# A change to a kernel

A Trainium2 kernel in raw Bass. Each change is traced through the code before it is run; then its result is given, and at the end why.

## The inputs

From the reference program:

~~~python
kernel_name = 'mk_xattn_ffn_d2_seqx_r8_9a0997'
~~~

The reference program's inputs, by name, type and shape:

~~~text
x: float32 [8, 256, 128]
ctx_1024: float32 [8, 256, 128]
L0_xattn_wq: float32 [128, 128]
L0_xattn_bq: float32 [128]
L0_xattn_wk: float32 [128, 128]
L0_xattn_bk: float32 [128]
L0_xattn_wv: float32 [128, 128]
L0_xattn_bv: float32 [128]
L0_xattn_wo: float32 [128, 128]
L0_xattn_bo: float32 [128]
L0_ffn_w1: float32 [512, 128]
L0_ffn_conv_w: float32 [512, 1, 3]
L0_ffn_conv_b: float32 [512]
L0_ffn_w2: float32 [128, 512]
L1_xattn_Wq: float32 [128, 1024]
L1_xattn_bq: float32 [1024]
L1_xattn_Wk: float32 [128, 1024]
L1_xattn_bk: float32 [1024]
L1_xattn_Wv: float32 [128, 1024]
L1_xattn_bv: float32 [1024]
L1_xattn_Wo: float32 [1024, 128]
L1_xattn_bo: float32 [128]
L1_ffn_gate_kernel: float32 [128, 16]
L1_ffn_gate_bias: float32 [16]
L1_ffn_w_gate: float32 [16, 128, 64]
L1_ffn_w_up: float32 [16, 128, 64]
L1_ffn_w_down: float32 [16, 64, 128]
L1_ffn_sw_gate: float32 [128, 128]
L1_ffn_sw_up: float32 [128, 128]
L1_ffn_sw_down: float32 [128, 128]
~~~

## The kernel

This version passes the check below. Parts that the changes do not touch are left out, as marked.

~~~python
from contextlib import ExitStack
import numpy as np
import concourse.bass as bass
from concourse import mybir
F32 = mybir.dt.float32
BF16 = mybir.dt.bfloat16
ALU = mybir.AluOpType
ACT = mybir.ActivationFunctionType
AX = mybir.AxisListType
P = 128
B, S = 8, 256
T = S // P
H0, D0 = 16, 8
WIN = 64
NB = S // WIN
KEYS = 2 * WIN
QT = 32
KT = WIN + QT
HG = 4
PARTS = 3
SLOT = {1: 0, 0: 1, 2: 2}
# ... lines 22 to 27 stand in the diff
BSTEP = P + 2 * B
E, M1 = 16, 64
EC = E * M1 // P
MC = EC + 1
RING = 3
AHEAD = 5
TOPK, GROUPS, TOPG, GSCALE = 4, 4, 2, 2.5
EG = E // GROUPS
LN_EPS, Q_EPS = 1e-5, 1e-5
MAGIC = 1.5 * 2.0 ** 23
MASKED = -1e30
GONE = -1e30
PICKED = -2e30
SCALE0 = float(D0) ** -0.5
# ... lines 42 to 51 stand in the diff
         "q2_big": T, "q2_int": T, "f_ps": T, "x2": T, "x2res": 1,
         "g_ps": 1, "g_sb": 1, "p_ps": 4, "p_sb": 4, "m_ps": 1, "m_sb": 1,
         "x3T_ps": 1, "x3T_sb": 1, "a_ps": 1, "x3": T, "x4T_ps": 1, "x4T_sb": 1,
         "lg_ps": 1, "lg_th": 1, "gate": 21, "cT_ps": 1, "cT_sb": 1,
         "gu_ps": MC, "cb_ps": EC // 2, "cb_sb": EC // 2, "g_silu": MC, "m_b": MC, "m_c": EC, "y_ps": 1, "out_sb": 1}
for _p in ("l1", "l2", "l3", "l4"):
    COUNT.update({_p + "_st": T, _p + "_mv": T, _p + "_ve": 1, _p + "_rs": 1, _p + "_xn": T})
def layers_kernel(nc, a, out):
    ctx = ExitStack()
    with ctx:
        def sb(name, shape, dt=F32):
            return ctx.enter_context(nc.sbuf_tensor(name, shape, dt))
        def ps(name, shape, dt=F32):
            return ctx.enter_context(nc.psum_tensor(name, shape, dt))
        sem = {n: ctx.enter_context(nc.semaphore(n)) for n in COUNT}
# ... lines 67 to 78 left out
        s_pad = ctx.enter_context(nc.semaphore("s_pad"))
        s_ones = ctx.enter_context(nc.semaphore("s_ones"))
        qd = nc.dram_tensor("qd", (PARTS * D0, H0, S), BF16, kind="Internal").ap()
        kd = nc.dram_tensor("kd", (PARTS * D0, H0, WIN + S), BF16, kind="Internal").ap()
        def have(eng, name, b, k=None):
            n = COUNT[name]
            if isinstance(b, int):
                if b >= 0:
                    eng.wait_ge(sem[name], b * n + (n if k is None else k + 1))
            else:
                eng.wait_ge(sem[name], b * n + (n if k is None else k + 1))
# ... lines 90 to 104 left out
        AT, BV = sb("AT", [P, H1, P]), sb("BV", [P, H1, P])
        csum = sb("csum", [P, (2 * H1 - 1) * B])
# ... lines 107 to 112 left out
        ident, identb, ones = sb("ident", [P, P]), sb("identb", [P, P], BF16), sb("ones", [P, P])
        mask_s = sb("mask_s", [P, T, KT], BF16)
        mask_t = sb("mask_t", [P, 2, WIN], BF16)
        denom = sb("denom", [P, HG, HG * D0])
# ... lines 117 to 121 left out
        ctxT = sb("ctxT_s", [P, WIN + S])
        ctx_all = sb("ctx_all", [P, B, S])
        xn = {p: sb(p + "_xn_s", [P, T, P]) for p in ("l1", "l2", "l3", "l4")}
        lst = {p: sb(p + "_st_s", [P, T, 6]) for p in xn}
        lmv = {p: sb(p + "_mv_s", [P, T, 2]) for p in xn}
        lve = {p: sb(p + "_ve_s", [P, T]) for p in xn}
        lrs = {p: sb(p + "_rs_s", [P, T]) for p in xn}
        xnT = sb("xnT", [P, S])
# ... lines 130 to 137 stand in the diff
        PT = sb("PT", [P, 2, H0, WIN])
        rden = sb("rden_s", [P, S])
        oT = sb("oT", [P, S])
        x1, x1k = sb("x1_s", [P, T, P]), sb("x1k_s", [P, T, P])
        am1, cl1, rc1, s1, iv1 = (sb(n, [P, T]) for n in ("am1", "cl1", "rc1", "s1", "iv1"))
        big1 = sb("big1", [P, T, P])
# ... lines 144 to 156 left out
        GK, Z = sb("GK", [P, H1 * D1]), sb("Z_s", [P, C1, P])
        WkT = sb("WkT_s", [P, H1 * D1])
# ... lines 159 to 171 left out
        cparts = sb("cparts", [P, T, PARTS, 32], BF16)
# ... lines 173 to 177 left out
        A = [ps(f"A{i}", [P, 512]) for i in range(2)]
        O = ps("O", [P, 2, S])
        F = [ps(f"F{i}", [P, 512]) for i in range(2)]
        MB = [ps(f"M{i}", [P, 512]) for i in range(3)]
        R = [MB[0], MB[1], F[0]]
# ... lines 183 to 186 left out
        def proj_bank(b):
            return A[1] if isinstance(b, int) and b == 0 else MB[1]
# ... lines 189 to 201 left out
        FILLS = ["mhalf", "eps", "pad", "ident", "identb", "mask_s", "mask_t", "K_empty", "V", "denom", "ones",
                 "cparts"] + ["denom_own"] * HG + ["pick"]
        CONSTS = ["ident", "identb"] + ["mask_s"] * 10 + ["mask_t"] * 3 + ["pick"] * PARTS
        def load(eng, group, tensors):
            for t_, n in tensors:
                eng.dma_start(t_[tuple([slice(None)] * len(t_.shape))], a[n]).then_inc(loaded[group], 16)
# ... lines 208 to 220 stand in the diff
        SV_BKD = SV_WQ + 3
        SV_DIAG = SV_BKD + 5
        SV_ABS = SV_DIAG + 2
        SV_SUMS = SV_ABS + 1
        SV_SCALES = SV_SUMS + 2
        SA_FREE, SA_AT = 1 + 6, 1 + 10
        @block.sync
        def _(sp):
            def load_x(b):
                have(sp, "xres", b - 1)
                have(sp, "l1_xn", b - 1)
                sp.dma_start(x_s[:, :, :], a["x"][b].rearrange("(t p) d -> p t d", p=P)).then_inc(sem["x_in"], 16)
            def load_ctxT(b):
                have(sp, "v_ps", b - 1)
                sp.dma_start(ctxT[:, WIN:], a["ctxT"][b]).then_inc(sem["ctxT_in"], 16)
            def load_ctx(b):
                have(sp, "g_ps", b - 1)
# ... lines 238 to 244 stand in the diff
                    have(sp, "qk_rows", b - 1)
                    have(sp, "qk_sb", b, 0)
                else:
                    have(sp, "split_mid" if part == 1 else "parts", b)
                sp.dma_start(qd[rows, :, :].rearrange("d h s -> (d h) s"), parts[:, part, 0, :])\
                    .then_inc(sem["low_kept" if part == 2 else "qk_kept"], 16)
                if part == 0:
                    have(sp, "qk_sb", b, 1)
                sp.dma_start(kd[rows, :, WIN:].rearrange("d h s -> (d h) s"), parts[:, part, 1, :])\
                    .then_inc(sem["low_kept" if part == 2 else "qk_kept"], 16)
            def spread_parts(b):
                for part in range(PARTS):
                    keep(b, part)
                have(sp, "st_ps", b - 1)
                have(sp, "qk_kept", b)
                spread_keys(sp, b, 0)
                spread_queries(sp, b, 0)
                have(sp, "low_kept", b)
                spread_queries(sp, b, 1)
                spread_keys(sp, b, 1)
# ... lines 265 to 271 stand in the diff
            load_x(0)
            load(sp, "l0", [(w0, "w0")])
            wait_made(sp, s_fill, FILLS, "pad")
            load_ctxT(0)
            load(sp, "l0", [(columns, "columns")])
            sp.dma_start(bo[:, :], a["bo"].partition_broadcast(P)).then_inc(loaded["l0"], 16)
            keep_pad()
            def iteration(t, nxt=True, nxt2=True, stage2=True):
                if nxt:
                    spread_parts(t + 1)
                if nxt2:
                    load_x(t + 2)
                    load_ctxT(t + 2)
                if nxt:
                    load_ctx(t + 1)
                if nxt:
                    spread_max(t + 1)
                if stage2:
                    store(t - 1)
# ... lines 291 to 305 stand in the diff
            sp.dma_start(bo1[:, :], a["bo1"].partition_broadcast(P)).then_inc(loaded["sums"], 16)
            sp.dma_start(ctx_all[:, :, :], a["ctxT"].rearrange("b p s -> p b s")).then_inc(loaded["sums"], 16)
            spread_max(0)
            spread_parts(1)
            load_x(2)
# ... lines 311 to 321 left out
            have(sp, "out_st", B - 1)
        @block.gpsimd
        def _(pool):
# ... lines 325 to 330 left out
            def make_idents():
                for m_, name in ((ident, "ident"), (identb, "identb")):
# ... lines 333 to 335 left out
            def make_masks():
                wait_made(pool, s_fill, FILLS, "mask_s")
                for j in range(P // QT):
                    m_ = mask_s[QT * j:QT * j + QT, :, :]
                    step(pool.affine_select(out=m_, in_=m_, compare_op=ALU.is_ge, fill=MASKED, base=0,
                                            pattern=[[0, T], [1, KT]], channel_multiplier=-1))
                    step(pool.affine_select(out=m_, in_=m_, compare_op=ALU.is_ge, fill=MASKED, base=WIN,
                                            pattern=[[0, T], [-1, KT]], channel_multiplier=1))
                    if QT * j < WIN:
                        m_ = mask_s[QT * j:QT * j + QT, 0, :]
                        step(pool.affine_select(out=m_, in_=m_, compare_op=ALU.is_ge, fill=MASKED, base=QT * j - WIN,
                                                pattern=[[1, KT]], channel_multiplier=0))
            def make_key_masks():
                wait_made(pool, s_fill, FILLS, "mask_t")
                step(pool.affine_select(out=mask_t[:, :, :], in_=mask_t[:, :, :], compare_op=ALU.is_ge, fill=MASKED,
                                        base=0, pattern=[[0, 2], [-1, WIN]], channel_multiplier=1))
                step(pool.affine_select(out=mask_t[:, :, :], in_=mask_t[:, :, :], compare_op=ALU.is_ge, fill=MASKED,
                                        base=WIN, pattern=[[0, 2], [1, WIN]], channel_multiplier=-1))
                step(pool.affine_select(out=mask_t[:, 0, :], in_=mask_t[:, 0, :], compare_op=ALU.is_ge, fill=MASKED,
                                        base=-WIN, pattern=[[0, WIN]], channel_multiplier=1))
            def make_pick():
                wait_made(pool, s_fill, FILLS, "pick")
                for k in range(PARTS):
# ... lines 359 to 368 left out
            def residual(b):
                have(pool, "x_in", b)
                have(pool, "x1", b - 1)
                pool.tensor_tensor(xres[:, :, :], x_s[:, :, :], bo[:, None, :].broadcast_to([P, T, P]), ALU.add)\
                    .then_inc(sem["xres"], 1)
            def split_rem(b):
                have(pool, "qk_sb", b)
# ... lines 376 to 380 left out
            def residual2(b):
                have(pool, "l3_xn", b)
                have(pool, "x3", b - 1)
                pool.tensor_tensor(x2res[:, :, :], x2[:, :, :], bo1[:, None, :].broadcast_to([P, T, P]), ALU.add)\
# ... lines 385 to 407 left out
            def own_biases():
                pool.wait_ge(s_fix, 3)
                pool.wait_ge(s_setv, SV_DIAG)
                pool.tensor_tensor(bown[:, :, :], brow[:, None, :].broadcast_to([P, B, P]),
                                   own[:, :, None].broadcast_to([P, B, P]), ALU.mult).then_inc(s_fixr, 1)
            def own_sums():
# ... lines 414 to 416 left out
                which = own[:, :, None].broadcast_to([P, B, P])
                pool.tensor_tensor(pown[:, :, :], psum_b[:, None, :].broadcast_to([P, B, P]), which, ALU.mult)\
# ... lines 419 to 444 left out
        def _(act):
            def front(b):
                have(act, "xnT_ps", b)
                have(act, "qk_ps", b - 1)
                nc.scalar.activation(xnT[:, :], front_bank(b)[:, 0:S], ACT.Copy).then_inc(sem["xnT_sb"], 1)
            def proj(b):
                have(act, "qk_ps", b)
                have(act, "qk_rows", b - 1)
                for high in (True, False):
                    for i, (bias, scale) in enumerate(((bqs[:, :], SCALE0), (bk, 1.0))):
                        nc.scalar.activation(parts[:, 0, i, :] if high else qk[:, i, :],
                                             proj_bank(b)[:, S * i:S * i + S],
                                             ACT.Identity, bias=bias, scale=scale).then_inc(sem["qk_sb"], 1)
            def split_mid(b):
                have(act, "split_r", b)
                nc.scalar.activation(parts[:, 1, :, :], rem[:, :, :], ACT.Copy).then_inc(sem["split_mid"], 1)
# ... lines 461 to 467 stand in the diff
            def ffn_in(b):
                have(act, "x1", b)
                have(act, "x2", b - 1)
                nc.scalar.activation(x1k[:, :, :], x1[:, :, :], ACT.Copy).then_inc(sem["x1_kept"], 1)
                have(act, "q1T_ps", b)
                have(act, "h_ps", b - 1)
                nc.scalar.activation(q1T[:, :], F[0][:, 0:P].bitcast(BF16), ACT.Copy).then_inc(sem["q1T_sb"], 1)
                have(act, "q1b_ps", b)
                have(act, "h_sb", b - 1)
                nc.scalar.activation(q1b[:, :], MB[1][:, 0:S], ACT.Copy).then_inc(sem["q1b_sb"], 1)
            def ffn_mid(b):
                for c in range(HC):
# ... lines 480 to 482 left out
                    nc.scalar.activation(hc[:, c, :], hs[:, c, 1:S + 1], ACT.Identity, bias=cb[:, c:c + 1],
                                         scale=cw[:, c, 1:2]).then_inc(sem["c_mid"], 1)
            def ffn_tanh(b, half):
                have(act, "c_all", b, 2 * half + 1)
                if half == 0:
                    have(act, "q2_int", b - 1)
                nc.scalar.activation(th[:, 2 * half:2 * half + 2, :], hc[:, 2 * half:2 * half + 2, :], ACT.Tanh, scale=0.5)\
                    .then_inc(sem["th"], 1)
            def ffn_out(b):
                have(act, "q2b_ps", b)
                have(act, "q2_big", b - 1)
                nc.scalar.activation(q2b[:, :], F[0][:, 0:S], ACT.Copy).then_inc(sem["q2b_sb"], 1)
            def gram(b):
                have(act, "g_ps", b)
                have(act, "p_ps", b - 1)
                nc.scalar.activation(G[:, :], F[0][:, 0:P], ACT.Copy).then_inc(sem["g_sb"], 1)
            def gram_values(b, k):
                have(act, "p_ps", b, k)
                have(act, "m_ps", b - 1)
                half = slice(4 * P * (k % 2), 4 * P * (k % 2) + 4 * P)
                dst = GK[:, half] if k < 2 else Z[:, :, :].rearrange("p c j -> p (c j)")[:, half]
                nc.scalar.activation(dst, F[1 - k % 2][:, :], ACT.Copy, scale=SCALE1 if k < 2 else 1.0)\
                    .then_inc(sem["p_sb"], 1)
            def attend(b):
                have(act, "x3T_ps", b)
                have(act, "a_ps", b - 1)
                nc.scalar.activation(x3T[:, :], MB[1][:, 0:S], ACT.Copy, bias=1.0).then_inc(sem["x3T_sb"], 1)
            def tokens4(b):
                have(act, "x4T_ps", b)
                have(act, "gu_ps", b - 1)
                nc.scalar.activation(x4T[:, :], MB[0][:, 0:S], ACT.Copy).then_inc(sem["x4T_sb"], 1)
# ... lines 514 to 522 left out
            def weights(b, k):
                have(act, "cb_ps", b, k)
                have(act, "m_c", b, 2 * k - 3) if k >= 2 else have(act, "m_c", b - 1)
                nc.scalar.activation(cbs[:, 2 * (k % 2):2 * (k % 2) + 2, :].rearrange("p c s -> p (c s)"), CB[k % 2], ACT.Copy)\
                    .then_inc(sem["cb_sb"], 1)
            def moe(b):
# ... lines 529 to 532 left out
                nc.scalar.activation(cT[:, :], MB[2][0:96, 0:P].bitcast(BF16), ACT.Copy).then_inc(sem["cT_sb"], 1)
                weights(b, 0)
                weights(b, 1)
                for c in range(AHEAD, MC):
                    experts(b, c)
                    if c in (AHEAD, AHEAD + 2):
                        weights(b, (c - AHEAD) // 2 + 2)
                nc.scalar.preload_act_table_set("exp_and_others")
            nc.scalar.preload_act_table_set("exp_and_others")
# ... lines 542 to 550 stand in the diff
            act.wait_ge(s_seta, 1)
            def setup(first, last):
                for k in range(2 * first, 2 * last):
                    r, odd = k // 2, k % 2
                    act.wait_ge(s_setp, (r + 2) % 4 + 1)
                    dst = (AT if r < 2 else BV)[:, 8 * (r % 2) + odd:8 * (r % 2) + 8:2, :]
                    nc.scalar.activation(dst, product_banks(r)[odd][:, :].rearrange("p (h j) -> p h j", j=P), ACT.Copy,
                                         scale=SCALE1 if k < 4 else 1.0).then_inc(s_seta, 1)
            def turned_keys():
                act.wait_ge(s_turn, 1)
                for half in range(2):
                    nc.scalar.activation(WkT[:, 4 * P * half:4 * P * half + 4 * P], product_banks(0)[half][:, :], ACT.Copy)\
                        .then_inc(s_seta, 1)
            def bias_row(i):
                act.wait_ge(s_rows, 1 + i)
                if i == 0:
                    nc.scalar.activation(arow[:, :], MB[1][:, 0:P], ACT.Copy, scale=SCALE1).then_inc(s_fix, 1)
                else:
                    nc.scalar.activation(brow[:, :], MB[1][:, 0:P], ACT.Copy).then_inc(s_fix, 1)
                    nc.scalar.activation(brow_n[:, :], MB[1][:, 0:P], ACT.Copy, scale=float(S)).then_inc(s_fix, 1)
            def sum_row(i):
                act.wait_ge(s_rows, 3 + i)
                nc.scalar.activation((usum, psum)[i][:, :], SUMS[i], ACT.Copy).then_inc(s_fix, 1)
            def iteration(t, stage1=True, stage2=True, nxt=True):
# ... lines 575 to 596 left out
                if stage1:
                    exps(t, 6, 2 * NB)
# ... lines 599 to 613 left out
                    experts(t - 1, 0)
                    experts(t - 1, 1)
                if stage2:
                    moe(t - 1)
            front(0)
            proj(0)
# ... lines 620 to 627 stand in the diff
            bias_row(1)
            front(1)
            proj(1)
            setup(1, 2)
            turned_keys()
            split_mid(1)
# ... lines 634 to 637 left out
            exps(0, 6, 2 * NB)
# ... lines 639 to 648 left out
        def _(pe):
# ... lines 650 to 655 left out
            def values_proj(b):
                have(pe, "ctxT_in", b)
                have(pe, "probs", b - 1)
                for n in range(NB):
                    last = pe.matmul(A[0][:, P * n:P * n + P], ctxT[:, WIN * n:WIN * n + KEYS], wv,
                                     start=True, stop=True)
# ... lines 662 to 711 stand in the diff
                if n == 0:
                    have(pe, "v_sb", b)
                    have(pe, "cb_sb", b - 2) if not isinstance(b, int) or b >= 2 else None
                    have(pe, "x1", b - 1)
                if n == 2:
                    have(pe, "cb_sb", b - 2) if not isinstance(b, int) or b >= 2 else None
                for what in range(first, last):
                    for h in range(HG):
                        for g in range(H0 // HG):
                            w = V[:, n, g, h, :] if what == 0 else denom[:, h, :]
                            c = 2 * WIN * what + WIN * (n % 2)
                            tile = pe.matmul(OV[n // 2][32 * g:32 * g + 32, c:c + WIN], w,
                                             PT[:, n % 2, HG * g + h, :], start=(h == 0), stop=(h == HG - 1),
                                             skip_group_check=True)
                if last == 2:
                    tile.then_inc(sem["pv_ps"], 1)
            def out_proj(b):
                have(pe, "o_div", b)
                for t in range(T):
                    last = pe.matmul(O[:, 0, P * t:P * t + P], oT[:, P * t:P * t + P], wo, start=True, stop=True)
                last.then_inc(sem["op_ps"], 1)
            def ffn_in(b):
# ... lines 734 to 736 left out
                for t in range(T):
                    last = pe.transpose(F[0][:, 0:P].bitcast(BF16)[:, P * t:P * t + P], int1[:, t, :], identb[:, :])
                last.then_inc(sem["q1T_ps"], 1)
                have(pe, "q1_inv", b)
                for t in range(T):
                    last = pe.matmul(MB[1][:, P * t:P * t + P], iv1[:, t:t + 1].broadcast_to([P, P]), ident[:, :],
# ... lines 743 to 761 left out
            def ffn_scale(b):
                have(pe, "q2_s", b)
                have(pe, "q2_max", b, 0)
                for t in range(T):
                    last = pe.matmul(F[0][:, P * t:P * t + P], s2[:, t:t + 1].broadcast_to([P, P]), ident[:, :],
                                     start=True, stop=True)
                last.then_inc(sem["q2b_ps"], 1)
            def ffn_down(b):
                have(pe, "q2_max", b)
                for t in range(T):
                    have(pe, "q2_int", b, t)
                    for c in range(HC):
                        last = pe.matmul(F[1][:, P * t:P * t + P], int2[:, c, P * t:P * t + P], w2q[:, P * c:P * c + P],
                                         start=(c == 0), stop=(c == HC - 1), skip_group_check=True)
                    last.then_inc(sem["f_ps"], 1)
            def gram(b):
                have(pe, "ctx_in", b)
# ... lines 779 to 783 left out
            def gram_values(b, k):
# ... lines 785 to 789 left out
                bank = F[1 - k % 2]
                if k < 2:
                    last = pe.matmul(bank[:, :], G[:, :], WkT[:, 4 * P * k:4 * P * k + 4 * P], start=True, stop=True)
                else:
                    for i in range(4):
                        for odd in range(2):
                            h = 8 * (k - 2) + 2 * i + odd
                            last = pe.matmul(bank[D1 * odd:D1 * odd + D1, P * i:P * i + P], GK[:, D1 * h:D1 * h + D1],
                                             BV[:, h, :], start=True, stop=True, skip_group_check=True)
                last.then_inc(sem["p_ps"], 1)
            def mix(b, first, last):
                if first == 0:
                    have(pe, "p_sb", b)
                    have(pe, "m_b", b - 1)
                for c in range(first, last):
# ... lines 805 to 810 left out
            def turn3(b):
                have(pe, "l3_xn", b)
                have(pe, "q1b_sb", b)
                have(pe, "qk_sb", b + 2) if not isinstance(b, int) or b < B - 2 else None
# ... lines 815 to 817 left out
            def attend(b):
                have(pe, "x3T_sb", b)
                have(pe, "m_sb", b)
                have(pe, "o_div", b + 1) if not isinstance(b, int) or b < B - 1 else None
# ... lines 822 to 834 left out
            def gate_up(b, c):
                if c == 1:
                    have(pe, "lg_th", b)
                if c >= RING:
                    have(pe, "m_b", b, c - RING)
                elif c == 2:
                    have(pe, "p_sb", b + 1) if not isinstance(b, int) or b < B - 1 else None
                bank = R[c % RING]
                pe.matmul(bank[:, 0:S], mg[:, c, :], x4T[:, :], start=True, stop=True)
                pe.matmul(bank[:, S:2 * S], mu[:, c, :], x4T[:, :], start=True, stop=True)\
                    .then_inc(sem["gu_ps"], 1)
            def turn_weights(b):
                have(pe, "gate", b)
                for t in range(T):
                    last = pe.transpose(MB[2][0:96, 0:P].bitcast(BF16)[:, P * t:P * t + P],
                                        cparts[:, t, :, :].rearrange("p k e -> p (k e)"), identb[:, :])
                last.then_inc(sem["cT_ps"], 1)
            def combine(b, k):
                if k == 0:
                    have(pe, "cT_sb", b)
                elif k == 1:
                    have(pe, "x1", b + 1) if not isinstance(b, int) or b < B - 1 else None
# ... lines 857 to 862 left out
            def down(b, c):
                if c < EC:
                    have(pe, "m_c", b, c)
                else:
                    have(pe, "m_b", b)
                for t in range(T):
                    last = pe.matmul(Y[:, P * t:P * t + P], inter[:, c, P * t:P * t + P], md[:, c, :],
                                     start=(c == 0 and t == 0), stop=(c == MC - 1), skip_group_check=True)
# ... lines 871 to 904 stand in the diff
                    max_rows(rows)
                down(b, 7)
                down(b, 8)
            def setup_bo():
                pe.matmul(O[:, 0, 0:P], bv.broadcast_to([P, P]), wo, start=True, stop=True).then_inc(s_bias, 1)
            def setup_products(first, last):
                if first < 2:
# ... lines 912 to 915 left out
                for k in range(first, last):
                    lhs, rhs = (Wk, Wq) if k < 2 else (Wv, Wo)
                    pair = product_banks(k)
                    if k < 2:
                        pe.wait_ge(s_seta, 1 + 2 * (k + 1))
                    for i in range(4):
                        c = 4 * (k % 2) + i
                        for odd in range(2):
                            p0 = D1 * odd
                            last = pe.matmul(pair[odd][:, P * i:P * i + P], lhs[p0:p0 + D1, c, :], rhs[p0:p0 + D1, c, :],
                                             start=True, stop=True, skip_group_check=True)
# ... lines 927 to 942 left out
            def setup_sum_row(i, first=0, last=H1):
                if first == 0:
                    pe.wait_ge(s_setv, SV_SUMS)
                w_ = (AT, BV)[i]
                for h in range(first, last):
                    at = B * (H1 - 1 - h)
                    ins = pe.matmul(SUMS[i], csum[:, at:at + P], w_[:, h, :], start=(h == 0), stop=(h == H1 - 1))
                if last == H1:
                    ins.then_inc(s_rows, 1)
            def iteration(t, stage1=True, stage2=True, nxt=True):
                if stage2:
                    ffn_in(t - 1)
                    mix(t - 1, 0, 1)
                    ffn_up(t - 1)
                    mix(t - 1, 1, 3)
                if nxt:
                    front(t + 1)
# ... lines 960 to 986 stand in the diff
                    ffn_down(t - 1)
                if stage1:
                    values(t, 3, 1, 2)
                    gram(t)
                if stage2:
# ... lines 992 to 1007 left out
                    gram_values(t, 3)
                if stage2:
                    logits(t - 1)
                    gate_up(t - 1, 0)
                    gate_up(t - 1, 1)
# ... lines 1013 to 1034 stand in the diff
                values_proj(1)
                gram_values(0, 2)
# ... lines 1037 to 1047 stand in the diff
                pe.wait_ge(s_fix, 5)
            wait_made(pe, s_const, CONSTS, "identb")
            front(0)
            pe.wait_ge(loaded["l0"], N_L0)
            have(pe, "ctxT_in", 0)
            pe.matmul(proj_bank(0)[:, S:2 * S], wk, ctxT[:, WIN:], start=True, stop=True)
            have(pe, "xnT_sb", 0)
            pe.matmul(proj_bank(0)[:, 0:S], wq, xnT[:, :], start=True, stop=True).then_inc(sem["qk_ps"], 1)
            setup_bo()
            values_proj(0)
            setup_products(2, 4)
            setup_bias_row(0)
            have(pe, "low_kept", 0)
            setup_products(0, 1)
# ... lines 1062 to 1072 stand in the diff
            first_iteration()
            iteration(1)
            with pe.Fori(2, B - 1) as t:
                iteration(t)
            iteration(B - 1, nxt=False)
            iteration(B, stage1=False, nxt=False)
        @block.vector
        def _(dve):
# ... lines 1081 to 1098 left out
            def front(b):
                have(dve, "x_in", b)
# ... lines 1101 to 1104 left out
            def values_in(b):
                have(dve, "v_ps", b)
                have(dve, "pv_ps", b - 1)
                src = A[0][:, :].rearrange("p (w h d) -> p w h d", h=HG, d=D0)
                dst = V[:, :, :, :, :].rearrange("p n g h c -> p (n g) (h c)")
                for h in range(HG):
# ... lines 1111 to 1118 stand in the diff
                                .rearrange("p (h c) -> p h c", c=KT), AX.X, ALU.max).then_inc(sem["rowmax"], 1)
            def max_parts(b):
                have(dve, "maxT_ps", b)
                have(dve, "max_rows", b - 1)
                v.tensor_scalar(nhl[:, 0, :], A[1][0:H0 * T, 0:P], -1.0, None, ALU.mult).then_inc(sem["max_hi"], 1)
                have(dve, "max_hi", b)
                v.scalar_tensor_tensor(out=nhl[:, 1, :], in0=A[1][0:H0 * T, 0:P], scalar=-1.0, in1=nhl[:, 0, :],
                                       op0=ALU.mult, op1=ALU.subtract).then_inc(sem["max_lo"], 1)
            def attn_out(b, half):
                have(dve, "pv_ps", b, 2 * half + 1)
                cols = slice(2 * WIN * half, 2 * WIN * half + 2 * WIN)
                v.reciprocal(rden[:, cols], OV[half][:, 2 * WIN:4 * WIN]).then_inc(sem["rden"], 1)
                have(dve, "rden", b, half)
                if half == 0:
                    have(dve, "op_ps", b - 1)
                v.tensor_tensor(oT[:, cols], OV[half][:, 0:2 * WIN], rden[:, cols], ALU.mult).then_inc(sem["o_div"], 1)
            def add1(b):
                have(dve, "op_ps", b)
                have(dve, "xres", b)
                have(dve, "x1_kept", b - 1)
                v.tensor_tensor(x1[:, :, :], O[:, 0, :].rearrange("p (t d) -> p t d", t=T), xres[:, :, :], ALU.add)\
                    .then_inc(sem["x1"], 1)
            def ffn_norm(b):
                have(dve, "x1", b)
                norm_stats("l2", x1, b)
# ... lines 1144 to 1165 left out
            def ffn_take(b):
                have(dve, "q1b_sb", b)
                have(dve, "c_all", b - 1)
                for f in range(2):
                    have(dve, "h_ps", b, f)
                    v.tensor_tensor(hs[:, 2 * f:2 * f + 2, 1:S + 1], F[f][:, :].rearrange("p (c s) -> p c s", c=2),
                                    q1b[:, None, :].broadcast_to([P, 2, S]), ALU.mult).then_inc(sem["h_sb"], 1)
            def ffn_conv(b, half):
                for c in (2 * half, 2 * half + 1):
# ... lines 1175 to 1177 left out
                for c in (2 * half, 2 * half + 1):
# ... lines 1179 to 1181 left out
            def ffn_silu(b, half):
                cs = slice(2 * half, 2 * half + 2)
                have(dve, "th", b, half)
# ... lines 1185 to 1200 left out
            def ffn_round2(b):
                have(dve, "q2b_sb", b)
                for t in range(T):
                    cols = slice(P * t, P * t + P)
                    v.tensor_tensor(th[:, :, cols], hc[:, :, cols], q2b[:, None, cols].broadcast_to([P, HC, P]), ALU.mult)\
                        .then_inc(sem["q2_big"], 1)
                have(dve, "f_ps", b - 1)
                for t in range(T):
                    cols = slice(P * t, P * t + P)
# ... lines 1210 to 1212 left out
            def add2(b):
                have(dve, "f_ps", b)
                have(dve, "q2_inv", b)
                have(dve, "x1_kept", b)
# ... lines 1217 to 1232 left out
            def route(b, rows):
                n = [0]
                between = {7: lambda: gate_by_up(b, 0), 10: lambda: gate_by_up(b, 1),
                           16: lambda: rows is None or row_max(rows, 0),
                           18: lambda: gate_by_up(b, 2),
                           20: lambda: rows is None or row_max(rows, 1)}
                def link(ins, wait=True):
# ... lines 1240 to 1243 left out
                    if wait and n[0] < COUNT["gate"]:
# ... lines 1245 to 1249 left out
                link(v.scalar_tensor_tensor(out=sc[:, :, :], in0=lth[:, :, :], scalar=0.5,
                                            in1=gbh[:, None, :].broadcast_to([P, T, E]), op0=ALU.mult, op1=ALU.add))
# ... lines 1252 to 1266 left out
                for t in range(T):
                    ins = v.tensor_tensor(emask[:, t, 0:E].rearrange("p (g e) -> p g e", g=GROUPS),
                                          sc[:, t, :].rearrange("p (g e) -> p g e", g=GROUPS),
                                          gsel[:, t, :, None].broadcast_to([P, GROUPS, EG]), ALU.mult)
# ... lines 1271 to 1296 left out
                assert n[0] == COUNT["gate"], n[0]
# ... lines 1298 to 1303 left out
            def finish(b):
                have(dve, "y_ps", b)
                have(dve, "out_st", b - 1)
# ... lines 1307 to 1312 left out
            def fill_first():
                put("mhalf", mhalf[:, :], -0.5)
                put("eps", eps[:, :], LN_EPS)
                put("pad", ctxT[:, 0:WIN], 0.0)
                put("ident", ident[:, :], 0.0)
                put("identb", identb[:, :], 0.0)
                put("mask_s", mask_s[:, :, :], 0.0)
                put("mask_t", mask_t[:, :, :], 0.0)
                put("K_empty", K[:, :, 0:WIN], 0.0)
                put("V", V[:, :, :, :, :], 0.0)
            def fill_small():
# ... lines 1324 to 1327 left out
                for h in range(HG):
                    put("denom_own", denom[:, h, D0 * h:D0 * h + D0], 1.0)
# ... lines 1330 to 1371 left out
            def put_diagonal(d_, b_):
                blocks = d_[:, :].rearrange("p (c x) -> p c x", x=BSTEP)
                for half in range(2):
                    rows = slice(D1 * half, D1 * half + D1)
                    step(v.tensor_copy(blocks[rows, :, B * half:B * half + B],
                                       b_[rows, :, None].broadcast_to([D1, C1, B])))
# ... lines 1378 to 1389 left out
            def setup_sums():
                dve.wait_ge(loaded["sums"], N_SUMS)
                step(v.tensor_reduce(csum[:, B * (H1 - 1):B * H1], ctx_all[:, :, :], AX.X, ALU.add))
                assert setv[0] == SV_SUMS, setv[0]
            def iteration(t, stage1=True, stage2=True, nxt=True, nxt2=True, second=False):
# ... lines 1395 to 1424 left out
                if stage1:
                    ffn_norm(t)
                    norm_apply("l2", x1, t)
# ... lines 1428 to 1448 left out
            def first_iteration():
# ... lines 1450 to 1456 left out
                norm_apply("l2", x1, 0)
# ... lines 1458 to 1493 left out
def _layout(inp):
    f = {k: np.asarray(v) for k, v in inp.items()}
    def tr(w):
        return w.reshape(H0, D0, -1).transpose(1, 0, 2).reshape(P, -1)
# ... lines 1498 to 1501 left out
    return {
        "x": f["x"], "ctx": f["ctx_1024"], "ctxT": f["ctx_1024"].transpose(0, 2, 1),
# ... lines 1504 to 1530 left out
~~~

## The check

Each version is built for the chip and then run in the instruction-level simulator with its race detector on. The run must end, and the outputs must be finite and agree with the reference within bounds. A version can fail by a data race, a semaphore race, a deadlock, NaN or inf, wrong values, a read of memory that it has not written, or a refusal by the build. The simulator fills memory that was never written with NaN and refuses most reads of bytes that still belong to an earlier tile.

## Change 1, to the kernel above

~~~diff
--- before.py
+++ after.py
@@ -22,6 +22,8 @@
 Q_FROM, K_FROM = (0, 1, 0), (0, 0, 1)
 WINDOWS = len(Q_FROM)
 ROWS = 2 * D0 * WINDOWS
+HALF = 64
+HH = H0 // 2
 HC = 4
 H1, D1 = 16, 64
 C1 = H1 * D1 // P
@@ -42,10 +44,10 @@
 SCALE1 = float(D1) ** -0.5
 INPUTS = ["x", "ctx", "ctxT", "w0", "columns", "bo", "w1", "w2", "Wq", "Wk", "Wv", "Wo", "bo1",
           "gk", "gb", "mg", "mu", "md"]
-COUNT = {"x_in": 16, "ctxT_in": 16, "ctx_in": 16, "qk_kept": 16 * 2 * (PARTS - 1), "low_kept": 32, "qk_rows": 16 * 2 * WINDOWS, "max_rows": 32, "out_st": 16,
+COUNT = {"x_in": 16, "ctxT_in": 16, "ctx_in": 16, "qk_kept": 16 * 2 * (PARTS - 1), "low_kept": 32, "qk_rows": 16 * 2 * 2 * WINDOWS, "max_rows": 32, "out_st": 16,
          "xres": 1, "xnT_ps": 1, "xnT_sb": 1, "qk_ps": 1, "qk_sb": 4, "split_r": 1, "split_mid": 1, "parts": 1,
-         "v_ps": 1, "v_sb": 1, "s_ps": 8, "rowmax": 8, "maxT_ps": 1, "max_hi": 1, "max_lo": 1,
-         "st_ps": 8, "probs": 8, "pv_ps": NB, "rden": 2, "o_div": 2, "op_ps": 1, "x1": 1, "x1_kept": 1,
+         "v_ps": 1, "v_sb": 1, "s_ps": 4, "rowmax": 8, "maxT_ps": 1, "max_hi": 1, "max_lo": 1,
+         "st_ps": 4, "probs": 8, "pv_ps": NB, "rden": 2, "o_div": 2, "op_ps": 1, "x1": 1, "x1_kept": 1,
          "q1_max": 1, "q1_clip": 1, "q1_rec": 1, "q1_s": 1, "q1_inv": 1, "q1_big": 2, "q1_int": 1, "q1T_ps": 1, "q1b_ps": 1,
          "q1T_sb": 1, "q1b_sb": 1, "h_ps": 2, "h_sb": 2, "c_mid": HC, "c_left": HC, "c_all": HC, "th": 2, "silu": 2,
          "hT_ps": 2, "q2_max": 2, "q2_clip": 1, "q2_rec": 1, "q2_s": 1, "q2_inv": 1, "q2b_ps": 1, "q2b_sb": 1,
@@ -130,8 +132,8 @@
         qk = sb("qk", [P, 2, S])
         rem = sb("rem", [P, 2, S])
         parts = sb("parts_s", [P, PARTS, 2, S], BF16)
-        Q = sb("Q", [ROWS + 2, H0, S], BF16)
-        K = sb("K", [ROWS + 2, H0, WIN + S], BF16)
+        Q = sb("Q", [HALF + ROWS + 2, HH, S], BF16)
+        K = sb("K", [HALF + ROWS + 2, HH, WIN + S], BF16)
         V = sb("V", [P, NB, H0 // HG, HG, HG * D0])
         mx = sb("mx", [P, H0, T])
         nhl = sb("nhl", [H0 * T, 2, P], BF16)
@@ -208,13 +210,19 @@
         def spread_queries(eng, b, slot):
             for w in range(WINDOWS):
                 if Q_FROM[w] == slot:
-                    eng.dma_start(Q[2 * D0 * w:2 * D0 * w + 2 * D0, :, :],
-                                  qd[D0 * slot:D0 * slot + 2 * D0, :, :]).then_inc(sem["qk_rows"], 16)
+                    for half in range(2):
+                        at = HALF * half + 2 * D0 * w
+                        eng.dma_start(Q[at:at + 2 * D0, :, :],
+                                      qd[D0 * slot:D0 * slot + 2 * D0, HH * half:HH * half + HH, :])\
+                            .then_inc(sem["qk_rows"], 16)
         def spread_keys(eng, b, slot):
             for w in range(WINDOWS):
                 if K_FROM[w] == slot:
-                    eng.dma_start(K[2 * D0 * w:2 * D0 * w + 2 * D0, :, :],
-                                  kd[D0 * slot:D0 * slot + 2 * D0, :, :]).then_inc(sem["qk_rows"], 16)
+                    for half in range(2):
+                        at = HALF * half + 2 * D0 * w
+                        eng.dma_start(K[at:at + 2 * D0, :, :],
+                                      kd[D0 * slot:D0 * slot + 2 * D0, HH * half:HH * half + HH, :])\
+                            .then_inc(sem["qk_rows"], 16)
         def wait_made(eng, sem_, steps, name):
             eng.wait_ge(sem_, len(steps) - steps[::-1].index(name))
         SV_WQ = 3 + C1
@@ -238,7 +246,8 @@
                 sp.dma_start(ctxn[:, :, :], a["ctx"][b].rearrange("(t p) d -> p t d", p=P)).then_inc(sem["ctx_in"], 16)
             def keep_pad():
                 wait_made(sp, s_fill, FILLS, "K_empty")
-                sp.dma_start(kd[:, :, 0:WIN], K[0:PARTS * D0, :, 0:WIN]).then_inc(s_pad, 16)
+                for half in range(2):
+                    sp.dma_start(kd[:, HH * half:HH * half + HH, 0:WIN], K[0:PARTS * D0, :, 0:WIN]).then_inc(s_pad, 16)
             def keep(b, part):
                 rows = slice(D0 * SLOT[part], D0 * SLOT[part] + D0)
                 if part == 0:
@@ -265,7 +274,8 @@
             def spread_max(b):
                 have(sp, "max_lo", b)
                 for part in range(2):
-                    sp.dma_start(Q[ROWS + part:ROWS + part + 1, :, :], nhl[:, part, :]).then_inc(sem["max_rows"], 16)
+                    sp.dma_start(Q[ROWS + part:HALF + ROWS + part + 1:HALF, :, :], nhl[:, part, :])\
+                        .then_inc(sem["max_rows"], 16)
             def store(b):
                 have(sp, "out_sb", b)
                 sp.dma_start(out[b].rearrange("(t p) d -> p t d", p=P), y[:, :, :]).then_inc(sem["out_st"], 16)
@@ -291,15 +301,15 @@
             keep(0, 0)
             load_ctxT(1)
             keep(0, 1)
+            load_x(1)
             keep(0, 2)
             have(sp, "qk_kept", 0)
             spread_queries(sp, 0, 0)
             have(sp, "low_kept", 0)
-            sp.wait_ge(s_pad, 16)
-            sp.wait_ge(s_ones, 1)
+            sp.wait_ge(s_pad, 32)
+            sp.wait_ge(s_ones, 2)
             spread_queries(sp, 0, 1)
             spread_keys(sp, 0, 1)
-            load_x(1)
             have(sp, "qk_rows", 0)
             load_ctx(0)
             load(sp, "ffn", FFN_LOADS)
@@ -461,7 +471,7 @@
             def exps(b, first, last):
                 for k in range(first, last):
                     n = k // 2
-                    have(act, "st_ps", b, k)
+                    have(act, "st_ps", b, n)
                     have(act, "pv_ps", b, n - 2) if n >= 2 else have(act, "pv_ps", b - 1, n + 2)
                     nc.scalar.activation(PT[:, n % 2, 8 * (k % 2):8 * (k % 2) + 8, :].rearrange("p h q -> p (h q)"),
                                          A[k % 2][:, :], ACT.Exp).then_inc(sem["probs"], 1)
@@ -542,9 +552,11 @@
             load(act, "queries", [(Wq, "Wq")])
             load(act, "keys", [(Wk, "Wk")])
             wait_made(act, s_fill, FILLS, "pad")
-            zeros = ctxT[32:ROWS + 2, None, None, 0:WIN].broadcast_to([ROWS + 2 - 32, H0, NB, WIN])
-            nc.scalar.activation(K[32:ROWS + 2, :, WIN:].rearrange("p h (n s) -> p h n s", s=WIN), zeros, ACT.Copy, bias=1.0)\
-                .then_inc(s_ones, 1)
+            for at in (32, HALF + 32):
+                end = at - 32 + ROWS + 2
+                zeros = ctxT[at:end, None, None, 0:WIN].broadcast_to([end - at, HH, NB, WIN])
+                nc.scalar.activation(K[at:end, :, WIN:].rearrange("p h (n s) -> p h n s", s=WIN), zeros, ACT.Copy, bias=1.0)\
+                    .then_inc(s_ones, 1)
             act.wait_ge(loaded["l0"], N_L0)
             load(act, "l1", L1_LOADS)
             nc.scalar.activation(bqs[:, :], bq, ACT.Copy, scale=SCALE0).then_inc(s_seta, 1)
@@ -620,8 +632,8 @@
             split_mid(0)
             setup(2, 4)
             bias_row(0)
-            act.wait_ge(s_pad, 16)
-            act.wait_ge(s_ones, 1)
+            act.wait_ge(s_pad, 32)
+            act.wait_ge(s_ones, 2)
             have(act, "qk_kept", 0)
             spread_keys(act, 0, 0)
             setup(0, 1)
@@ -662,50 +674,54 @@
                 last.then_inc(sem["v_ps"], 1)
             def qk_proj(b):
                 have(pe, "xnT_sb", b)
+                have(pe, "ctxT_in", b)
                 bank = proj_bank(b)
                 pe.matmul(bank[:, 0:S], wq, xnT[:, :], start=True, stop=True)
                 pe.matmul(bank[:, S:2 * S], wk, ctxT[:, WIN:], start=True, stop=True).then_inc(sem["qk_ps"], 1)
-            def row_scores(b, first, last):
-                if first == 0:
+            def row_pair(b, pair):
+                t, j4 = pair // 2, pair % 2
+                lower, upper = A[1], A[0]
+                if pair == 0:
                     have(pe, "qk_rows", b)
-                for k in range(first, last):
-                    t, hg = k // 4, k % 4
-                    bank = A[(k + 1) % 2]
-                    if k == 0:
-                        have(pe, "qk_sb", b)
-                        have(pe, "probs", b - 1)
-                    elif k == 1:
-                        have(pe, "v_sb", b)
-                    else:
-                        have(pe, "rowmax", b, k - 2)
+                    have(pe, "qk_sb", b)
+                    have(pe, "probs", b - 1)
+                    have(pe, "v_sb", b)
+                else:
+                    have(pe, "rowmax", b, 2 * pair - 2)
+                for bank in (lower, upper):
+                    if pair and bank is upper:
+                        have(pe, "rowmax", b, 2 * pair - 1)
                     pe.matmul(bank[:, 0:HG * KT], identb[:, :], mask_s[:, t:t + 1, :].broadcast_to([P, HG, KT]),
                               start=True, stop=False, skip_group_check=True)
-                    for h in range(HG):
-                        for j in range(P // QT):
-                            q0 = P * t + QT * j
+                for h in range(HG):
+                    for j in range(P // QT):
+                        q0 = P * t + QT * j
+                        for half, bank in ((0, lower), (1, upper)):
+                            r0 = HALF * half
                             tile = pe.matmul(bank[QT * j:QT * j + QT, KT * h:KT * h + KT],
-                                             Q[0:ROWS, HG * hg + h, q0:q0 + QT], K[0:ROWS, HG * hg + h, q0:q0 + KT],
+                                             Q[r0:r0 + ROWS, HG * j4 + h, q0:q0 + QT],
+                                             K[r0:r0 + ROWS, HG * j4 + h, q0:q0 + KT],
                                              start=False, stop=(h == HG - 1), skip_group_check=True)
-                    tile.then_inc(sem["s_ps"], 1)
+                tile.then_inc(sem["s_ps"], 1)
             def max_rows(b):
                 have(pe, "rowmax", b)
                 pe.transpose(A[1][0:H0 * T, 0:P], mx[:, :, :].rearrange("p h t -> p (h t)"), ident[:, :])\
                     .then_inc(sem["maxT_ps"], 1)
-            def key_scores(b, k):
-                n, half = k // 2, k % 2
-                if k == 0:
+            def key_pair(b, n):
+                if n == 0:
                     have(pe, "max_rows", b)
-                if k == 1:
                     have(pe, "max_lo", b)
-                if k >= 2:
-                    have(pe, "probs", b, k - 2)
-                bank = A[k % 2]
-                pe.matmul(bank[:, :], identb[:, :], mask_t[:, min(n, 1):min(n, 1) + 1, :].broadcast_to([P, 8, WIN]),
-                          start=True, stop=False, skip_group_check=True)
-                for h in range(8):
-                    last = pe.matmul(bank[:, WIN * h:WIN * h + WIN], K[:, 8 * half + h, WIN * n:WIN * n + KEYS],
-                                     Q[:, 8 * half + h, WIN * n:WIN * n + WIN], start=False, stop=(h == 7),
-                                     skip_group_check=True)
+                for half in range(2):
+                    if n:
+                        have(pe, "probs", b, 2 * n - 2 + half)
+                    pe.matmul(A[half][:, :], identb[:, :], mask_t[:, min(n, 1):min(n, 1) + 1, :].broadcast_to([P, HH, WIN]),
+                              start=True, stop=False, skip_group_check=True)
+                for h in range(HH):
+                    for half in range(2):
+                        rows = slice(HALF * half, HALF * half + ROWS + 2)
+                        last = pe.matmul(A[half][:, WIN * h:WIN * h + WIN], K[rows, h, WIN * n:WIN * n + KEYS],
+                                         Q[rows, h, WIN * n:WIN * n + WIN], start=False, stop=(h == HH - 1),
+                                         skip_group_check=True)
                 last.then_inc(sem["st_ps"], 1)
             def values(b, n, first=0, last=2):
                 have(pe, "probs", b, 2 * n + 1)
@@ -871,34 +887,30 @@
                 if c == MC - 1:
                     last.then_inc(sem["y_ps"], 1)
             def experts(b, rows):
-                def scores(k):
+                def scores(pair):
                     if rows is not None:
-                        row_scores(rows, k, k + 1)
+                        row_pair(rows, pair)
                 scores(0)
                 gate_up(b, 2)
+                gate_up(b, 3)
+                gate_up(b, 4)
                 scores(1)
-                gate_up(b, 3)
-                scores(2)
-                gate_up(b, 4)
-                scores(3)
                 turn_weights(b)
                 gate_up(b, 5)
                 combine(b, 0)
                 combine(b, 1)
-                scores(4)
                 gate_up(b, 6)
                 down(b, 0)
+                scores(2)
                 combine(b, 2)
-                scores(5)
                 down(b, 1)
                 gate_up(b, 7)
                 down(b, 2)
                 combine(b, 3)
                 down(b, 3)
-                scores(6)
                 gate_up(b, 8)
+                scores(3)
                 down(b, 4)
-                scores(7)
                 down(b, 5)
                 down(b, 6)
                 if rows is not None:
@@ -960,27 +972,23 @@
                 if stage2:
                     mix(t - 1, 3, 4)
                 if stage1:
-                    for k in range(2):
-                        key_scores(t, k)
+                    key_pair(t, 0)
                 if stage2:
                     mix(t - 1, 4, 6)
                 if nxt:
                     qk_proj(t + 1)
                 if stage1:
-                    for k in range(2, 4):
-                        key_scores(t, k)
+                    key_pair(t, 1)
                     values(t, 0)
                 if stage2:
                     ffn_turn(t - 1)
                 if stage1:
-                    key_scores(t, 4)
-                    key_scores(t, 5)
+                    key_pair(t, 2)
                     values(t, 1)
                 if stage2:
                     ffn_scale(t - 1)
                 if stage1:
-                    key_scores(t, 6)
-                    key_scores(t, 7)
+                    key_pair(t, 3)
                     values(t, 2)
                     values(t, 3, 0, 1)
                 if stage2:
@@ -1013,22 +1021,18 @@
                 if stage2:
                     experts(t - 1, t + 1 if nxt else None)
             def first_iteration():
-                key_scores(0, 0)
-                key_scores(0, 1)
-                key_scores(0, 2)
-                key_scores(0, 3)
+                key_pair(0, 0)
+                key_pair(0, 1)
                 pe.wait_ge(s_bias, 2)
                 pe.wait_ge(s_seta, SA_AT)
                 gram(0)
                 values(0, 0)
-                key_scores(0, 4)
-                key_scores(0, 5)
+                key_pair(0, 2)
                 gram_values(0, 0)
                 have(pe, "qk_sb", 1)
                 setup_scales()
                 values(0, 1)
-                key_scores(0, 6)
-                key_scores(0, 7)
+                key_pair(0, 3)
                 gram_values(0, 1)
                 values(0, 2)
                 values(0, 3)
@@ -1037,11 +1041,10 @@
                 out_proj(0)
                 gram_values(0, 3)
                 setup_sum_row(0)
-                row_scores(1, 0, 2)
-                for k in range(2, 6):
-                    setup_sum_row(1, 4 * (k - 2), 4 * (k - 2) + 4)
-                    row_scores(1, k, k + 1)
-                row_scores(1, 6, 8)
+                row_pair(1, 0)
+                for pair in range(1, 4):
+                    setup_sum_row(1, (0, 6, 11)[pair - 1], (6, 11, H1)[pair - 1])
+                    row_pair(1, pair)
                 max_rows(1)
                 wait_made(pe, s_const, CONSTS, "pick")
                 pe.wait_ge(s_setv, SV_SCALES)
@@ -1062,11 +1065,13 @@
             pe.wait_ge(s_fix, 1)
             setup_bias_row(1)
             wait_made(pe, s_const, CONSTS, "mask_t")
-            row_scores(0, 0, 4)
+            row_pair(0, 0)
+            row_pair(0, 1)
             pe.wait_ge(s_fix, 3)
             front(1)
+            row_pair(0, 2)
             qk_proj(1)
-            row_scores(0, 4, 8)
+            row_pair(0, 3)
             max_rows(0)
             setup_products(1, 2)
             setup_turned_keys()
@@ -1111,8 +1116,8 @@
                     ins = v.tensor_copy(dst[:, :, (HG * D0 + D0) * h:(HG * D0 + D0) * h + D0], src[:, :, h, :])
                 ins.then_inc(sem["v_sb"], 1)
             def row_max(b, k):
-                t, hg = k // 4, k % 4
-                have(dve, "s_ps", b, k)
+                t, hg = k // 4, 2 * (k % 2) + (k // 2) % 2
+                have(dve, "s_ps", b, k // 2)
                 if k == 0:
                     have(dve, "maxT_ps", b - 1)
                 v.tensor_reduce(mx[:, HG * hg:HG * hg + HG, t], A[(k + 1) % 2][:, 0:HG * KT]
~~~

### Trace

1. Hunks in order:
   - Constants `HALF`=64 and `HH`=8.
   - `COUNT`: `qk_rows` 192, `s_ps` 4, `st_ps` 4.
   - `Q` becomes [114,8,256] and `K` becomes [114,8,320].
   - `spread_queries` and `spread_keys` issue two DMAs per window.
   - `keep_pad` issues two DMAs on `s_pad`.
   - `spread_max` writes with a partition step of 64.
   - SP prologue: `load_x(1)` earlier, waits of 32 and 2.
   - `exps` waits `st_ps` by n. The ones fill runs twice, and ACT has matching waits.
   - PE: `qk_proj` gains a `ctxT_in` wait; `row_pair` and `key_pair` replace the single-bank forms.
   - `experts`, `first_iteration` and the prologue are reordered; in `iteration`, `key_pair` replaces the old calls in place.
   - `row_max` gets a new head group and index.

2. Counts. ROWS = 2·8·3 = 48. Queries issue 3 windows × 2 halves = 6 DMAs and keys 6, so 12·16 = 192 = 16·2·2·3. Every printed wait on `qk_rows` asks for a full batch, so mixing SP and ACT increments at b=0 cannot satisfy a partial wait. `s_pad` reaches 32 and `s_ones` reaches 2; both waiting queues ask for those values.

3. Spread contents. For slot 0, `Q_FROM` gives w=0,2, with destinations 0, 64, 32, 96; slot 1 gives w=1 at 16, 80. Each moves `qd[8*slot:8*slot+16, 8*half:+8, :]`, [16,8,256] on both sides. Rows 0..47 hold heads 0..7 and rows 64..111 hold heads 8..15. Keys are alike, with length 320. The highest row is 113 of 114.

4. Are any K bytes unwritten? `K_empty` writes `K[:, :, 0:WIN]` over all 114 rows. The ones fill covers 32..49 and 96..113 for columns from 64: 18 partitions starting at 32 and 96, each inside one quadrant. Its input `ctxT[at:end, ..., 0:WIN]` is the zeroed pad, awaited by name. Window w=2 later overwrites 32..47 and 96..111, after `s_ones` 2. Rows 48, 49, 112, 113 keep ones. Rows 50..63 are never written by the spreads, and the slices read 0:48, 64:112, 0:50, 64:114, so no matmul reads them.

5. `keep_pad`: `K[0:24, :, 0:64]` is [24,8,64], matching each half of `kd`. Both reads finish before `spread_keys` overwrites those K rows, because both issuers wait `s_pad` 32.

6. `spread_max`: `Q[48+part : 113+part : 64]` picks 48+part and 112+part. The destination streams half, head in half, then 256 positions. The source `nhl[:, part, :]` is [32,128] with partition = 2h+t. Element (h,t,s) falls at h·256+128t+s, which is half=h//8, head h%8, position 128t+s. Totals are 4096 on both sides. Could this be misaddressed? The Trainium skill says a DMA takes the partition from dim 0 only and warns about later dims stepping partitions. The written destination steps partitions in dim 0 alone, and so does the source. The shapes differ, as 16 heads in one row against [32,128] differed before. Whether a builder re-splits the source into [2,16,128] is not visible in the lines, so this stays the riskiest access.

7. `row_pair`. Pair p has t=p//2, j4=p%2. `A[1]` receives heads 4·j4+h and `A[0]` heads 8+4·j4+h. `row_max` k=0: A[1], hg=0. k=1: A[0], hg=2. k=2: A[1], hg=1. k=3: A[0], hg=3. k=7: t=1, A[0], hg=3. These agree, and `s_ps` index k//2 is the pair. Reuse: pair 1 waits `rowmax` 0 for A[1] and 1 for A[0]; pair 3 waits 4 and 5. Pair 0 takes `qk_sb`, `probs` of b-1 and `v_sb`, covering the projection in A[1] at b=0 and the values in A[0].

8. Do two row tiles hit one bank at once? Rows 0..47 write A[1] and rows 64..111 write A[0]; in `key_pair` the lower rows write A[0] and the upper A[1]. Each bank sees one row tile per group, opened by a 128-row mask matmul with `start=True` that clears and sets all four quadrants. Later matmuls add. Changing which row tile owns a bank, from `row_pair` to `key_pair`, has waits on `rowmax` and `max_lo` between; going back, pair 0 waits `probs` of b-1. Bases 0 and 64 are legal row positions.

9. A single increment sits on the last, upper-half matmul. Does it cover the lower bank? Matmuls complete in program order, concurrent tiles included, by the Trainium skill's TensorE page. It does.

10. `key_pair`: n=1 waits `probs` 0 for A[0] and 1 for A[1]; n=3 waits 4 and 5. `exps` k waits `st_ps` n=k//2 and reads A[k%2], heads 8·(k%2)+h, matching `half`. exps 2 now needs both banks of n=1, hence probs 1, which ACT produces earlier. The WAR on Q/K uses the full `st_ps` of b-1, value 4b.

11. `experts` order. `scores(1)` waits `rowmax` 0 and 1. DVE reaches those at links 16 and 20, with `gate_by_up` 0, 1, 2 at links 7, 10, 18; gate_up 0..2 are issued already. `turn_weights` follows, as its 21 links include both maxima. `scores(2)` wants `rowmax` 2 and 3 before `combine(b, 2)`; previously the rowmax 3 wait came after it. The DVE lines following the links are left out. With products and maxima alternating from c=3, rowmax 3 would need gate_up 4 and `scores(1)`, both issued. `scores(3)` wants rowmax 4 and 5, after gate_up 8. No cycle shows in the printed lines.

12. Prologue: `row_pair(0, 2)` now stands between `front(1)` and `qk_proj(1)`. Would it overwrite the bank of `front(1)`? `front_bank` is left out. In the loop `front(t + 1)` is followed by key scores into A before `qk_proj`, so the loop's front bank is outside A. Only a special case for b=1 would break this. The DVE wait order around rowmax 2 and 3 is also not printed; `front(1)` still precedes pair 2.

13. `first_iteration`: sum row 1 is split 0..6, 6..11, 11..16, all 16 heads once, with the wait at first=0 and the increment at last=16. Pair 0 is still issued before the `SV_SUMS` wait.

14. `load_x(1)` before `keep(0, 2)` waits `xres` 0 and `l1_xn` 0; neither printed producer needs part 2. `ctxT_in` for b is loaded one iteration ahead behind `v_ps` of b-1. PE reaches that first.

15. Weighing: counts, heads, bank reuse and initialised bytes all close. The riskiest new access is the step-64 `spread_max`, closed by the dim-0 stepping and order in step 6. Second is the unseen DVE interleave, a possible deadlock. The forecast is that the kernel will pass.

Verdict before the run: it passes the check (chance of passing: 79 in 100).

### Result

The version passed the check. It also gave the right result on a Trainium2 chip.

## Why change 1 passed

A near version failed with a data race:

~~~text
RaceCondition: Single-core race (core 0)
READ(ctxT_s) without proper synchronization with prior op WRITE(ctxT_s) that updates ctxT_in to 48, but this READ only waited on ctxT_in >= 32. The prior op is SDMA packets on HWDGE queue of SP (qSPDynamicHW) engines 0,1,2,3,4,5,6,7,8,9,10,11,12,13,14,15 (#49 on engine 0).
Prior Instruction I-127 :  SP DMACopy wait:S[v_ps]>=2 out=[dt.float32@ctxT_s_set+64:[[320, 128], [1, 256]]] in=[dt.float32@in_ctxT_set+65536:[[256, 128], [1, 256]]] queue=qSPDynamicHW mode=Copy oob_is_err=True cce_op=AluOpType.bypass single_packet=False ant_dge_precooked=True  update:S[ctxT_in]+=16
[cut]
~~~

From that version to this one:

~~~diff
--- before.py
+++ after.py
@@ -675,4 +675,5 @@
             def qk_proj(b):
                 have(pe, "xnT_sb", b)
+                have(pe, "ctxT_in", b)
                 bank = proj_bank(b)
                 pe.matmul(bank[:, 0:S], wq, xnT[:, :], start=True, stop=True)
~~~

The easiest place to break is the read of `ctxT[:, WIN:]` in `qk_proj`. The added `have(pe, "ctxT_in", b)` keeps it right: for b=2 it waits for 48.

The message names the write of `ctxT` for b=2: input offset 65536 = 2·128·256, after `v_ps` 2. The near version's read had waited only for 32. It names no reader, but the differing line makes that likely `qk_proj(2)`, reached in `iteration(1)`.

The kernel before this change had no such wait either. Its protection was likely indirect. SP's `iteration` issues `load_ctxT(t + 2)` before `spread_max(t + 1)`. PE waits for `max_rows` in its key scores before `qk_proj`.

By the Trainium skill's DMA page, each engine's semaphore increment lands only after that engine's earlier writes. The engine count is the largest number up to 16 that divides both slowest non-1 dims. The old `spread_max` destination had 16 heads against 32 source partitions, so 16 engines. The new one has 2 rows against 32, so 2 engines. `max_rows` then says nothing about the other 14 engines' share of `ctxT`. SP's order around the first trip is partly left out, so this chain is likely rather than shown.

The new wait cannot deadlock on the printed path: `values_proj(1)`, which raises `v_ps` to 2, precedes `qk_proj(2)` on PE.

The trace in hindsight. The forecast was right. Its reasons missed the central risk. Step 6 checked the addresses of `spread_max` but not its engine count, which falls from 16 to 2. Step 14 noted only when `ctxT` is loaded and never tied the new wait in `qk_proj` to a lost protection.

Step 13 is false: "Pair 0 is still issued before the `SV_SUMS` wait". `setup_sum_row(0)`, with first=0, makes that wait just before `row_pair(1, 0)`.

Steps 11 and 12 rested on left-out DVE lines and on the unseen `front_bank`. The pass settles in the simulator the addressing doubt of step 6 and the deadlock doubt of step 11; the chip run gave the right result too.

To carry over. When the access pattern of a DMA on an HWDGE queue (SP or ACT) changes its slowest non-1 dim, recount its engines and find every earlier DMA on that queue whose data was covered only by this one's semaphore; where the count has fallen below the earlier DMA's, each such reader must be ordered by another wait that covers that data.
